# A change to a kernel

A Trainium2 kernel in raw Bass for eight cores. Each change is traced through the code before it is run; then its result is given, and at the end why.

## The inputs

From the reference program:

~~~python
kernel_name = 'mk_seq_postln_d2_jaxref_r8_5086c0'
~~~

The reference program's inputs, by name, type and shape, before any split over the cores:

~~~text
L0_attn_x: float32 [16, 256, 128]
L0_attn_log_A: float32 [128, 32]
L0_attn_B_w: float32 [32, 128]
L0_attn_B_b: float32 [32]
L0_attn_C_w: float32 [32, 128]
L0_attn_C_b: float32 [32]
L0_attn_D_skip: float32 [128]
L0_attn_dt_w: float32 [128, 128]
L0_attn_dt_b: float32 [128]
L0_ffn_w_freq_real: float32 [128, 128]
L0_ffn_w_freq_imag: float32 [128, 128]
L0_ffn_bias: float32 [128]
L1_attn_xk: float32 [4, 128, 128]
L1_attn_xv: float32 [4, 128, 128]
L1_attn_time_decay: float32 [128, 1]
L1_attn_time_first: float32 [128, 1]
L1_attn_time_mix_k: float32 [1, 1, 128]
L1_attn_time_mix_v: float32 [1, 1, 128]
L1_attn_time_mix_r: float32 [1, 1, 128]
L1_attn_Wk: float32 [128, 128]
L1_attn_Wv: float32 [128, 128]
L1_attn_Wr: float32 [128, 128]
L1_attn_Wo: float32 [128, 128]
L1_ffn_w_gate: float32 [352, 128]
L1_ffn_w_up: float32 [352, 128]
L1_ffn_w_down: float32 [128, 352]
~~~

## The kernel

This version passes the check below. Parts that the changes do not touch are left out, as marked.

~~~python
from contextlib import ExitStack
import numpy as np
import concourse.bass as bass
from concourse import mybir
F32 = mybir.dt.float32
BF16 = mybir.dt.bfloat16
I32 = mybir.dt.int32
ALU = mybir.AluOpType
ACT = mybir.ActivationFunctionType
AX = mybir.AxisListType
CORES = 8
P = 128
BATCH, SEQ = 16, 256
NSEQ = BATCH // CORES
T = NSEQ * SEQ
NT = T // P
TPS = SEQ // P
NST = 32
DL = P // NST
NG = P // DL
QD = P // 32
FF = 352
FCH = [(0, 128), (128, 128), (256, 96)]
NFT = len(FCH)
QB = 16
WGU = 2 * NFT * P
WQN = WGU + FF
LN_EPS = 1e-5
K_CLAMP, K_EPS = 60.0, 1e-8
EXP_MASK = 0x7F800000
X_STEPS = 9
LEAD = 3
HALF_DOWN = 1.0 - 2.0 ** -24
MAGIC = 1.5 * 2.0 ** 22
(V_DTB, V_BB, V_CB, V_D, V_DECAY, V_FIRST, V_MK, V_MV, V_MR, V_BIAS, V_LOGA) = range(11)
NV = V_LOGA + NG
F_DT, F_ID4 = NV, NV + P
F_X = F_ID4 + 32
(W_B, W_C, W_ID, W_FR, W_FI, W_COS, W_SIN, W_NSIN, W_K, W_V, W_R, W_O, W_CEN, W_G) = range(14)
NW = W_CEN + 1
(C_LAM0, C_FIRST, C_LAM, C_EPS, C_D1, C_1MK, C_1MV, C_1MR) = range(8)
NGL = NG // QD
NF, NM = 2, 6
NB, NH = 4, 8
ITEMS = [((g, g + 1), s) for s in range(NSEQ) for g in range(0, NG, 2)]
NI = len(ITEMS)
N0 = NI // NSEQ
BATCHES = [[i, i + 1] for i in range(0, NI, 2)]
BATCH_OF = [b for b, items in enumerate(BATCHES) for _ in items]
B0 = BATCH_OF[N0 - 1] + 1
RED_LAG = 5
VEC_READS = (NI - 1,)
READ_COUNT = [sum(j not in VEC_READS for j in range(i + 1)) for i in range(NI)]
READ_COUNT_V = [sum(j in VEC_READS for j in range(i + 1)) for i in range(NI)]
DT_BANK, U_BANK = (0, 1), (2, 3, 4)
Y_BANK = (5, 6)
NU_BANK = len(U_BANK)
Z_BANK, B_BC, C_BC = 1, 7, 4
PREP_BANK = 7
UNITS = [(0, 0, TPS)] + [(1, t, 1) for t in range(TPS)]
NU = len(UNITS)
TILES_TO = [s * TPS + t0 + n for s, t0, n in UNITS]
UNIT_OF = [u for u, (_, _, n) in enumerate(UNITS) for _ in range(n)]
A_BANK, B_BANK = (7, 0, 2), (4, 1, 3)
V_BANK, V_COL = (Y_BANK[0], A_BANK[1], A_BANK[2]), (0, SEQ, SEQ)
G_BANK, UP_BANK = (7, 4, 0, 2), (5, 6, 1, 3)
def build(nc, first_in, mats, wq_in, red_in, out):
    with ExitStack() as ctx:
        def sb(name, shape, dt=F32):
            return ctx.enter_context(nc.sbuf_tensor(name, shape, dt))
        def sem(name):
            return ctx.enter_context(nc.semaphore(name))
        def sems(name, n=NU):
            return [sem(f"{name}{i}") for i in range(n)]
        first = sb("first", [P, F_X + T])
        vec, w_dt, id4, xt = first[:, 0:NV], first[:, F_DT:F_DT + P], first[:, F_ID4:F_X], first[:, F_X:]
        mat = sb("mat", [P, NW + 1, P])
        ident = mat[:, W_ID, :]
        wq = sb("wq", [P, WQN])
        red = sb("red", [P, 60])
        idle = sb("idle", [P, T], BF16)
        cst = sb("cst", [P, 8])
        asc = sb("asc", [P, NG])
# ... lines 84 to 86 left out
        diag = sb("diag", [P, P])
        sel = sb("sel", [3 * 32, NGL, DL, NST], BF16)
        selp = sb("selp", [P, (NM - NF) // 2, QD, DL, NST], BF16)
        sel32 = sb("sel32", [P, QD, DL, NST])
        biasb = sb("biasb", [P, P])
        pq = sb("pq", [P, 2, P])
        mfftT = sb("mfftT", [P, P])
# ... lines 94 to 107 left out
        dtt = sb("dtt", [P, T])
        uu = sb("uu", [P, T])
        rest = sb("rest", [P, 2, T])
        part = sb("part", [P, 2, 3, T], BF16)
        du3 = sb("du3", [3 * 32, 2, QD, T], BF16)
        brep = sb("brep", [P, T])
        crep = sb("crep", [P, T])
# ... lines 115 to 117 left out
        def both(name, shape, dt=F32):
            return [sb(f"{name}{s}", shape, dt) for s in range(NSEQ)]
# ... lines 120 to 147 left out
        def tiles(name, shape, dt=F32):
            return [sb(f"{name}{t}", shape, dt) for t in range(NT)]
# ... lines 150 to 159 left out
        rs4 = tiles("rs4", [P, 1])
        yo = tiles("yo", [P, P])
        bank = [ctx.enter_context(nc.psum_tensor(f"bank{i}", [P, T], F32)) for i in range(8)]
        s_first = sem("x0_vecs_dt_loaded"); s_bc = sem("bc_weights_loaded"); s_x1 = sem("x1_loaded")
        s_id = sem("identity_loaded"); s_red = sem("reduction_loaded"); s_wq = sem("ffn_weights_loaded"); s_late = sem("late_mats_loaded")
        s_out = sem("out_stored")
        idle_ok = sem("idle_operand"); g_prep = sem("gpsimd_prep"); a_prep = sem("scalar_prep"); v_prep = sem("vector_prep")
        p_prep = sem("tensor_prep")
        sel_v = sem("selectors_vector"); selp_g = sem("selectors_by_part_gpsimd"); sel_g = sem("selectors_gpsimd"); w_steps = sem("weight_quant_vector"); w_pool = sem("weight_quant_gpsimd")
        z_mm = sem("dt_product"); b_mm = sem("b_product"); c_mm = sem("c_product")
        sp_abs = sem("softplus_scalar"); sp_pos = sem("softplus_positive"); dt_ok = sem("dt_ready")
        u_ok = sem("u_ready"); b_ok = sem("b_ready"); c_ok = sem("c_ready")
        hi_dt = sem("dt_parts_scalar"); hi_u = sem("u_parts_scalar")
        lo_dt = sem("dt_remainders"); lo_u = sem("u_remainders")
        moved = sem("parts_moved")
        dt_sp = sem("dt_spread"); u_sp = sem("u_spread"); decay_ok = sem("decay"); drive_ok = sem("drive")
# ... lines 176 to 193 left out
        def blocks(a):
            return a.rearrange("p (b e) -> p b e", e=QB)
        def spread(s):
            return s.unsqueeze(2).to_broadcast([P, s.shape[1], QB])
        def seqs(a):
            return a.rearrange("p (s t) -> p s t", s=NSEQ)
        def tile(a, i):
            return a[:, i * P:(i + 1) * P]
        def cols(u):
            _, t0, n = UNITS[u]
            return slice(t0 * P, (t0 + n) * P)
        def tiles_of(u):
            _, t0, n = UNITS[u]
            return range(t0, t0 + n)
        def seq_cols(s):
            return slice(s * SEQ, (s + 1) * SEQ)
        def slots(a, i):
            return a[:, seq_cols(ITEMS[i][1])].unsqueeze(1).to_broadcast([P, 2, SEQ])
        block = ctx.enter_context(nc.Block())
        prepared = {}
        @block.sync
        def _(sp):
            sp.dma_start(first[:, 0:F_X + SEQ], first_in[:, 0:F_X + SEQ]).then_inc(s_first, 16)
            sp.dma_start(ident, mats[:, W_ID, :]).then_inc(s_id, 16)
            sp.dma_start(mat[:, W_B:W_ID, :], mats[:, W_B:W_ID, :]).then_inc(s_bc, 16)
            sp.dma_start(first[:, F_X + SEQ:], first_in[:, F_X + SEQ:]).then_inc(s_x1, 16)
            sp.dma_start(red[:, :], red_in).then_inc(s_red, 16)
            sp.dma_start(wq[:, :], wq_in).then_inc(s_wq, 16)
            sp.dma_start(mat[:, W_FR:NW, :], mats[:, W_FR:NW, :]).then_inc(s_late, 16)
            for s in range(NSEQ):
                for j, (dt_done, u_done, n) in enumerate(((hi_dt, hi_u, 1), (hi_dt, hi_u, 2), (lo_dt, lo_u, 2))):
                    sp.wait_ge(dt_done, 2 * s + n)
                    sp.wait_ge(u_done, 2 * s + n)
                    for q in range(QD):
                        sp.dma_start(du3[32 * j:32 * j + 32, :, q, seq_cols(s)],
                                     part[32 * q:32 * q + 32, :, j, seq_cols(s)]).then_inc(moved, 16)
            for t in range(NT):
                sp.wait_ge(yo_ok[t], 1)
                sp.dma_start(out[t * P:(t + 1) * P, :], yo[t][:, :]).then_inc(s_out, 16)
            sp.wait_ge(s_out, 16 * NT)
        @block.gpsimd
        def _(pool):
            nc.gpsimd.memset(nhalf[:, :], -0.5).then_inc(g_prep, 1)
            nc.gpsimd.memset(zeros[:, :], 0.0).then_inc(g_prep, 1)
            for s in range(NSEQ):
                nc.gpsimd.memset(x2T[s][:, 0:1], 0.0).then_inc(g_prep, 1)
                nc.gpsimd.memset(sk[s][:, 0:1], 0.0).then_inc(g_prep, 1)
                nc.gpsimd.memset(skv[s][:, 0:1], 0.0).then_inc(g_prep, 1)
            for a in av:
                nc.gpsimd.memset(seqs(a[:, :])[:, :, 0:1], 0.0).then_inc(g_prep, 1)
            pool.wait_ge(s_first, 16)
            nc.gpsimd.tensor_copy(sel[:, :, :, :], id4[0:3 * 32, :].rearrange("p (g d) -> p g d", d=DL).unsqueeze(3)
                                  .to_broadcast([3 * 32, NGL, DL, NST])).then_inc(sel_g, 1)
            pool.wait_ge(s_id, 16)
            for j in range((NM - NF) // 2):
                nc.gpsimd.tensor_copy(selp[:, j, :, :, :], ident.rearrange("p (q d) -> p q d", q=QD)
                                      [:, :, DL * (j + 1):DL * (j + 2)].unsqueeze(3)
                                      .to_broadcast([P, QD, DL, NST])).then_inc(selp_g, 1)
            def lowest(s):
                c = seq_cols(s)
                for k, (hi, lo) in enumerate(((hi_dt, lo_dt), (hi_u, lo_u))):
                    pool.wait_ge(hi, 2 * s + 2)
                    pool.wait_ge(lo, 2 * s + 1)
                    nc.gpsimd.tensor_tensor(part[:, k, 2, c], rest[:, k, c], part[:, k, 1, c], ALU.subtract).then_inc(lo, 1)
            lowest(0)
            pool.wait_ge(c_ok, 1)
            def second_rest():
                c = seq_cols(1)
                for k, (whole, hi, lo) in enumerate(((dtt, hi_dt, lo_dt), (uu, hi_u, lo_u))):
                    pool.wait_ge(hi, 3)
                    nc.gpsimd.tensor_tensor(rest[:, k, c], whole[:, c], part[:, k, 0, c], ALU.subtract).then_inc(lo, 1)
            def second_dt_u():
                c = seq_cols(1)
                pool.wait_ge(sp_pos, 2)
                pool.wait_ge(sp_abs, 6)
                nc.gpsimd.tensor_tensor(dtt[:, c], pos[:, c], neg[:, c], ALU.add).then_inc(dt_ok, 1)
                pool.wait_ge(dt_ok, 2)
                pool.wait_ge(s_x1, 16)
                nc.gpsimd.tensor_tensor(uu[:, c], dtt[:, c], xt[:, c], ALU.mult).then_inc(u_ok, 1)
            def read(i):
                if i == N0:
                    pool.wait_ge(c_ok, 2)
                pool.wait_ge(state_ok, i + 1)
                if i >= NH:
                    pool.wait_ge(red_ok, BATCH_OF[i - NH] + 1)
                nc.gpsimd.tensor_tensor(seqs(pp[i % NH][:, :]), seqs(hh[i % NH][:, :]), slots(crep, i),
                                        ALU.mult).then_inc(read_g, 1)
            def rsqrt(i, u, squares, done):
                s, t0, n = UNITS[u]
                w = slice(t0, t0 + n)
                pool.wait_ge(squares, TILES_TO[u])
                nc.gpsimd.tensor_scalar(ve[s][:, i, w], ss[s][:, i, w], 1.0 / P, LN_EPS, ALU.mult, ALU.add).then_inc(done, 1)
                pool.wait_ge(done, 2 * u + 1)
                nc.gpsimd.tensor_tensor(rstd[s][:, i, w], ve[s][:, i, w], nhalf[:, w], ALU.pow).then_inc(done, 1)
            def numerator(u):
                s, c = UNITS[u][0], cols(u)
                pool.wait_ge(kve_ok, u + 1)
                pool.wait_ge(skv_ok, u + 1)
                nc.gpsimd.tensor_tensor(wkv[s][:, c], kve[s][:, c], skv[s][:, c], ALU.add).then_inc(wkv_ok, 1)
            def gated(u):
                s, c = UNITS[u][0], cols(u)
                pool.wait_ge(wkv_ok, u + 1)
                pool.wait_ge(th_ok, 2 * u + 2)
                nc.gpsimd.tensor_tensor(o1[s][:, c], th[s][:, c], wkv[s][:, c], ALU.mult).then_inc(o1_ok, 1)
            def normalise_h(t):
                pool.wait_ge(h_v[t], 4)
                nc.gpsimd.tensor_tensor(blocks(hn[t][:, :]), blocks(hv[t][:, :]), spread(hri[t][:, :]),
                                        ALU.mult).then_inc(h_g[t], 1)
            def requantise_h(t):
                pool.wait_ge(h_v[t], 7)
                nc.gpsimd.tensor_tensor(hn[t][:, :], hn[t][:, :], hp[t][:, :], ALU.subtract).then_inc(h_g[t], 1)
                pool.wait_ge(h_g[t], 2)
                nc.gpsimd.tensor_tensor(blocks(hv[t][:, :]), blocks(hn[t][:, :]), spread(hsc[t][:, :]),
                                        ALU.mult).then_inc(h_g[t], 1)
            def back_on_scales(begin, end):
                c, b = slice(begin, end), slice(begin // QB, end // QB)
                pool.wait_ge(w_steps, 6)
                nc.gpsimd.tensor_tensor(wn[:, c], wn[:, c], wp[:, c], ALU.subtract).then_inc(w_pool, 1)
                pool.wait_ge(w_pool, 4 if begin else 2)
# ... lines 313 to 359 left out
        def _(act):
            def step(ins, name):
                prepared[name] = len(prepared) + 1
                ins.then_inc(a_prep, 1)
            nc.scalar.preload_act_table_set("natural_log_exp_and_others")
            act.wait_ge(s_first, 16)
            step(nc.scalar.activation(asc[:, :], vec[:, V_LOGA:V_LOGA + NG], ACT.Exp), 'minus A')
            def softplus(s):
                c = seq_cols(s)
                z = bank[PREP_BANK if s else Z_BANK][:, 0:SEQ]
                act.wait_ge(z_mm, s + 1)
                nc.scalar.activation(neg[:, c], z, ACT.Abs, bias=vec[:, V_DTB:V_DTB + 1]).then_inc(sp_abs, 1)
                act.wait_ge(sp_abs, 3 * s + 1)
                nc.scalar.activation(neg[:, c], neg[:, c], ACT.Exp, scale=-1.0).then_inc(sp_abs, 1)
                act.wait_ge(sp_abs, 3 * s + 2)
                nc.scalar.activation(neg[:, c], neg[:, c], ACT.Ln, bias=1.0).then_inc(sp_abs, 1)
            softplus(0)
            act.wait_ge(a_prep, prepared['minus A'])
            step(nc.scalar.activation(asc[:, :], asc[:, :], ACT.Copy, scale=-1.0), 'A')
            def decay(i):
                act.wait_ge(dt_sp, i + 1)
                if i >= NB:
                    act.wait_ge(state_ok, i - NB + 1)
                a, dt = seqs(av[i % NB][:, :]), seqs(bank[DT_BANK[i % 2]][:, :])
                for k, g in enumerate(ITEMS[i][0]):
                    ins = nc.scalar.activation(a[:, k, 1:SEQ], dt[:, k, 1:SEQ], ACT.Exp, scale=asc[:, g:g + 1])
                ins.then_inc(decay_ok, 1)
            def split_high(s):
                c = seq_cols(s)
                act.wait_ge(dt_ok, s + 1)
                nc.scalar.activation(part[:, 0, 0, c], dtt[:, c], ACT.Copy).then_inc(hi_dt, 1)
                act.wait_ge(u_ok, s + 1)
                nc.scalar.activation(part[:, 1, 0, c], uu[:, c], ACT.Copy).then_inc(hi_u, 1)
            def split_middle(s):
                c = seq_cols(s)
                act.wait_ge(lo_dt, 2 * s + 1)
                nc.scalar.activation(part[:, 0, 1, c], rest[:, 0, c], ACT.Copy).then_inc(hi_dt, 1)
                act.wait_ge(lo_u, 2 * s + 1)
                nc.scalar.activation(part[:, 1, 1, c], rest[:, 1, c], ACT.Copy).then_inc(hi_u, 1)
            def second_b_c():
                c = seq_cols(1)
                act.wait_ge(c_mm, 2)
                nc.scalar.activation(brep[:, c], bank[PREP_BANK][:, 0:SEQ], ACT.Identity,
                                     bias=vec[:, V_BB:V_BB + 1]).then_inc(b_ok, 1)
                nc.scalar.activation(crep[:, c], bank[PREP_BANK][:, SEQ:T], ACT.Identity,
                                     bias=vec[:, V_CB:V_CB + 1]).then_inc(c_ok, 1)
            def prep(g):
                if g == 1:
                    step(nc.scalar.activation(cst[:, C_D1:C_D1 + 1], vec[:, V_D:V_D + 1], ACT.Identity, bias=1.0), 'd plus 1')
                    act.wait_ge(s_id, 16)
                    act.wait_ge(a_prep, prepared['d plus 1'])
                    step(nc.scalar.activation(diag[:, :], ident, ACT.Copy, scale=cst[:, C_D1:C_D1 + 1]), 'diag')
                if g == 2:
                    step(nc.scalar.activation(cst[:, C_LAM0:C_LAM0 + 1], vec[:, V_DECAY:V_DECAY + 1], ACT.Exp), 'decay')
                    step(nc.scalar.activation(cst[:, C_FIRST:C_FIRST + 1], vec[:, V_FIRST:V_FIRST + 1], ACT.Exp), 'first')
                    step(nc.scalar.activation(cst[:, C_1MK:C_1MR + 1], vec[:, V_MK:V_MR + 1], ACT.Identity, scale=-1.0, bias=1.0), '1 - mix')
                if g == 3:
                    softplus(1)
                if g == 6:
                    second_b_c()
                if g == 8:
                    act.wait_ge(a_prep, prepared['decay'])
                    step(nc.scalar.activation(cst[:, C_LAM:C_LAM + 1], cst[:, C_LAM0:C_LAM0 + 1], ACT.Exp, scale=-1.0), 'lam')
                    act.wait_ge(a_prep, prepared['lam'])
                    step(nc.scalar.activation(lam_row[:, :], zeros[:, :], ACT.Identity, bias=cst[:, C_LAM:C_LAM + 1]), 'lam row')
                    step(nc.scalar.activation(cst[:, C_EPS:C_EPS + 1], zeros[:, 0:1], ACT.Copy, bias=K_EPS), 'eps')
                    step(nc.scalar.activation(biasb[:, :], zeros[:, 0:P], ACT.Identity, bias=vec[:, V_BIAS:V_BIAS + 1]), 'bias')
                if g == 11:
                    act.wait_ge(p_prep, 1)
                    step(nc.scalar.activation(pq[:, :, :], bank[PREP_BANK][:, 0:2 * P].rearrange("p (a b) -> p a b", b=P),
                                              ACT.Copy, scale=1.0 / P), 'pq')
                if g == 13:
                    act.wait_ge(p_prep, 2)
                    step(nc.scalar.activation(mfftT[:, :], bank[PREP_BANK][:, 0:P], ACT.Copy), 'mfftT')
                if g == 15:
                    act.wait_ge(p_prep, 3)
                    step(nc.scalar.activation(mfftC[:, :], bank[PREP_BANK][:, 0:P], ACT.Copy), 'mfftC')
                if g == 17:
                    act.wait_ge(p_prep, 4)
                    step(nc.scalar.activation(mat[:, W_G, :], bank[PREP_BANK][:, 0:P], ACT.Copy), 'G')
                    step(nc.scalar.activation(cb_rep[:, :], bank[PREP_BANK][:, P:2 * P], ACT.Copy), 'cb')
                    step(nc.scalar.activation(woc[:, :], bank[PREP_BANK][:, 2 * P:3 * P], ACT.Copy, scale=0.5), 'woc')
                if 9 <= g < 12:
                    i = g - 9
                    if i == 0:
                        act.wait_ge(s_late, 16)
                    step(nc.scalar.activation(wmix[:, 2 * i, :], mat[:, W_K + i, :], ACT.Copy,
                                              scale=vec[:, V_MK + i:V_MK + i + 1]), f'mix {2 * i}')
                    step(nc.scalar.activation(wmix[:, 2 * i + 1, :], mat[:, W_K + i, :], ACT.Copy,
                                              scale=cst[:, C_1MK + i:C_1MK + i + 1]), f'mix {2 * i + 1}')
            def gate_up_weights():
                for o, b, name, n in ((wgT, UP_BANK[0], 'wgT', 5), (wuT, G_BANK[0], 'wuT', 6)):
                    act.wait_ge(p_prep, n)
                    step(nc.scalar.activation(o[:, :], bank[b][:, 0:FF], ACT.Copy), name)
            def down_weights():
                act.wait_ge(p_prep, 7)
                for j, (_, n) in enumerate(FCH):
                    step(nc.scalar.activation(wdT[0:n, j, :], bank[A_BANK[1]][0:n, j * P:(j + 1) * P], ACT.Copy), f'wdT {j}')
            def y_out(u):
                s, c = UNITS[u][0], cols(u)
                act.wait_ge(red_ok, (B0, len(BATCHES))[s])
                nc.scalar.activation(yT[s][:, c], bank[Y_BANK[s]][:, c], ACT.Copy).then_inc(y_sb, 1)
# ... lines 462 to 466 left out
            def squares1(u):
                act.wait_ge(l1_mm, u + 1)
                squares(0, u, lambda k, t: bank[A_BANK[u]][:, 2 * k * P:(2 * k + 1) * P], sq1)
            def squares2(u):
                act.wait_ge(zc_ok, TILES_TO[u])
                squares(1, u, lambda k, t: zc[UNITS[u][0]][:, t, :], sq2)
# ... lines 473 to 489 left out
            def gate(u):
# ... lines 491 to 493 left out
                act.wait_ge(th_ok, 2 * u + 1)
                nc.scalar.activation(th[s][:, c], th[s][:, c], ACT.Identity, bias=1.0).then_inc(th_ok, 1)
            def key_value_first(u):
                s, c = UNITS[u][0], cols(u)
                act.wait_ge(kv_ok, u + 1)
                nc.scalar.activation(kve[s][:, c], kv[s][:, c], ACT.Copy, scale=cst[:, C_FIRST:C_FIRST + 1]).then_inc(kve_ok, 1)
            def squares3(u):
                act.wait_ge(z3_mm, u + 1)
                squares(2, u, lambda k, t: tile(bank[A_BANK[u]][:, :], k), sq3)
# ... lines 503 to 512 left out
            def silu(t):
                act.wait_ge(gu_mm[t], 1)
                nc.scalar.activation(hg[t][:, :], bank[G_BANK[t]][:, 0:FF], ACT.Silu).then_inc(hg_ok[t], 1)
# ... lines 516 to 524 left out
            def out_rows(t):
                act.wait_ge(rs4_ok[t], 2)
                nc.scalar.activation(yo[t][:, :], bank[G_BANK[t]][:, 0:P], ACT.Copy, scale=rs4[t][:, :]).then_inc(yo_ok[t], 1)
            split_high(0)
            act.wait_ge(a_prep, prepared['A'])
            for i in range(NI):
                decay(i)
                if i == 0:
                    split_middle(0)
                if i == 7:
                    split_high(1)
                if i == 9:
                    split_middle(1)
# ... lines 538 to 596 left out
        @block.vector
        def _(dve):
            nc.vector.memset(idle[:, :], 0.0).then_inc(idle_ok, 1)
            dve.wait_ge(s_id, 16)
            nc.vector.tensor_copy(sel32[:, :, :, :], ident.rearrange("p (q d) -> p q d", q=QD)[:, :, 0:DL]
                                  .unsqueeze(3).to_broadcast([P, QD, DL, NST])).then_inc(sel_v, 1)
            dve.wait_ge(s_first, 16)
            def positive(s):
                c = seq_cols(s)
                dve.wait_ge(sp_abs, 3 * s + 1)
                nc.vector.tensor_scalar(pos[:, c], bank[PREP_BANK if s else Z_BANK][:, 0:SEQ], vec[:, V_DTB:V_DTB + 1], 0.0,
                                        ALU.add, ALU.max).then_inc(sp_pos, 1)
            def first_b():
                c = seq_cols(0)
                dve.wait_ge(b_mm, 1)
                nc.vector.tensor_scalar(brep[:, c], bank[B_BC][:, 0:SEQ], vec[:, V_BB:V_BB + 1], None,
                                        ALU.add).then_inc(b_ok, 1)
            def first_c():
                c = seq_cols(0)
                dve.wait_ge(c_mm, 1)
                nc.vector.tensor_scalar(crep[:, c], bank[C_BC][:, 0:SEQ], vec[:, V_CB:V_CB + 1], None,
                                        ALU.add).then_inc(c_ok, 1)
            def first_rest():
                c = seq_cols(0)
                for k, (whole, hi, lo) in enumerate(((dtt, hi_dt, lo_dt), (uu, hi_u, lo_u))):
                    dve.wait_ge(hi, 1)
                    nc.vector.tensor_tensor(rest[:, k, c], whole[:, c], part[:, k, 0, c], ALU.subtract).then_inc(lo, 1)
            def first_dt_u():
                c = seq_cols(0)
                dve.wait_ge(sp_pos, 1)
                dve.wait_ge(sp_abs, 3)
                nc.vector.tensor_tensor(dtt[:, c], pos[:, c], neg[:, c], ALU.add).then_inc(dt_ok, 1)
                dve.wait_ge(dt_ok, 1)
                nc.vector.tensor_tensor(uu[:, c], dtt[:, c], xt[:, c], ALU.mult).then_inc(u_ok, 1)
            def weight_scales():
                dve.wait_ge(s_wq, 16)
                nc.vector.tensor_reduce(wam[:, :], blocks(wq[:, :]), AX.X, ALU.max,
                                        apply_absolute_value=True).then_inc(w_steps, 1)
                dve.wait_ge(w_steps, 1)
                nc.vector.tensor_scalar(wsc[:, :], wam[:, :], 1.0 / 6.0, 1e-12, ALU.mult, ALU.max).then_inc(w_steps, 1)
                dve.wait_ge(w_steps, 2)
                nc.vector.reciprocal(wri[:, :], wsc[:, :]).then_inc(w_steps, 1)
            positive(0)
            first_b()
            first_dt_u()
            first_c()
            first_rest()
            def drive(i):
                if i == 0:
                    dve.wait_ge(b_ok, 1)
                if i == N0:
                    dve.wait_ge(b_ok, 2)
                dve.wait_ge(u_sp, i + 1)
                driven = seqs(bank[U_BANK[i % NU_BANK]][:, :])
                nc.vector.tensor_tensor(driven, driven, slots(brep, i), ALU.mult).then_inc(drive_ok, 1)
            def scan(i):
                dve.wait_ge(drive_ok, i + 1)
# ... lines 654 to 656 left out
                nc.vector.tensor_tensor_scan(hh[i % NH][:, :], av[i % NB][:, :], bank[U_BANK[i % NU_BANK]][:, :], 0.0,
                                             ALU.mult, ALU.add).then_inc(state_ok, 1)
            def read(i):
                dve.wait_ge(state_ok, i + 1)
                dve.wait_ge(c_ok, 1 if i < N0 else 2)
                if i >= NH:
                    dve.wait_ge(red_ok, BATCH_OF[i - NH] + 1)
                nc.vector.tensor_tensor(seqs(pp[i % NH][:, :]), seqs(hh[i % NH][:, :]), slots(crep, i),
                                        ALU.mult).then_inc(read_v, 1)
            def rounded_weights(step):
                if step == 0:
                    dve.wait_ge(w_pool, 1)
                    nc.vector.tensor_single_scalar(wp[:, :].bitcast(I32), wn[:, :].bitcast(I32), EXP_MASK,
                                                   ALU.bitwise_and).then_inc(w_steps, 1)
                if step == 1:
                    dve.wait_ge(w_steps, 4)
                    nc.vector.tensor_scalar(wp[:, :], wp[:, :], 1.0, MAGIC, ALU.max, ALU.mult).then_inc(w_steps, 1)
                if step == 2:
                    dve.wait_ge(w_steps, 5)
                    nc.vector.scalar_tensor_tensor(wn[:, :], wn[:, :], HALF_DOWN, wp[:, :], ALU.mult,
                                                   ALU.add).then_inc(w_steps, 1)
            def fourier_rows(u):
                s = UNITS[u][0]
# ... lines 680 to 696 left out
            def key_scan(u):
                dve.wait_ge(kc_ok, u + 1)
                decayed_sum(u, sk, kc, sk_ok)
# ... lines 700 to 705 left out
            def key_value_scan(u):
                dve.wait_ge(kv_ok, u + 1)
                decayed_sum(u, skv, kv, skv_ok)
# ... lines 709 to 779 left out
            def regrid_h(t):
                dve.wait_ge(h_v[t], 7)
                nc.vector.tensor_tensor(hn[t][:, :], hn[t][:, :], hp[t][:, :], ALU.subtract).then_inc(h_g[t], 1)
# ... lines 783 to 852 left out
        def _(pe):
            def mm(o, lhsT, rhs, start=True, stop=True, **kw):
                return nc.tensor.matmul(o, lhsT, rhs, start=start, stop=stop, **kw)
            pe.wait_ge(idle_ok, 1)
            for _ in range(11):
                mm(bank[Y_BANK[0]][:, 0:SEQ], idle[:, 0:P], idle[:, 0:SEQ])
            pe.wait_ge(s_first, 16)
            mm(bank[Z_BANK][:, 0:SEQ], w_dt, xt[:, seq_cols(0)]).then_inc(z_mm, 1)
            pe.wait_ge(s_bc, 16)
            mm(bank[B_BC][:, 0:SEQ], mat[:, W_B, :], xt[:, seq_cols(0)]).then_inc(b_mm, 1)
            mm(bank[C_BC][:, 0:SEQ], mat[:, W_C, :], xt[:, seq_cols(0)]).then_inc(c_mm, 1)
            def spread_to(o, i, src, each, stacked):
                groups, s = ITEMS[i]
                c = seq_cols(s)
                for k, g in enumerate(groups):
                    gl, q = divmod(g, QD)
                    to = o[:, k * SEQ:(k + 1) * SEQ]
                    if i < NF:
                        ins = mm(to, sel32[:, q, :, :].rearrange("p d n -> p (d n)"), src[:, c])
                    elif i < NM:
                        for j in range(3):
                            ins = mm(to, selp[:, gl - 1, q, :, :].rearrange("p d n -> p (d n)"), each[:, j, c], j == 0, j == 2)
                    else:
                        ins = mm(to, sel[:, gl, :, :].rearrange("p d n -> p (d n)"), stacked[:, q, c])
                return ins
            def spread_item(i):
                if i == 0:
                    pe.wait_ge(sel_v, 1)
                    pe.wait_ge(dt_ok, 1)
                if i == 1:
                    pe.wait_ge(sp_pos, 1)
                if i == NF:
                    for done in (hi_dt, hi_u, lo_dt, lo_u):
                        pe.wait_ge(done, 2)
                    pe.wait_ge(selp_g, (NM - NF) // 2)
                if i == NM:
                    pe.wait_ge(moved, 16 * 3 * QD)
                    pe.wait_ge(sel_g, 1)
                if i == N0:
                    pe.wait_ge(moved, 2 * 16 * 3 * QD)
                if i >= 2:
                    pe.wait_ge(decay_ok, i - 1)
                spread_to(bank[DT_BANK[i % 2]], i, dtt, part[:, 0, :, :], du3[:, 0, :, :]).then_inc(dt_sp, 1)
                if i == 0:
                    pe.wait_ge(u_ok, 1)
                if i == U_BANK.index(C_BC):
                    pe.wait_ge(c_ok, 1)
                if i >= NU_BANK:
                    pe.wait_ge(state_ok, i - NU_BANK + 1)
                spread_to(bank[U_BANK[i % NU_BANK]], i, uu, part[:, 1, :, :], du3[:, 1, :, :]).then_inc(u_sp, 1)
            def skip():
                pe.wait_ge(a_prep, prepared['diag'])
                pe.wait_ge(s_x1, 16)
                for s in range(NSEQ):
                    mm(bank[Y_BANK[s]][:, 0:SEQ], diag[:, :], xt[:, s * SEQ:(s + 1) * SEQ], True, False,
                       skip_group_check=True)
            def reduce_batch(b):
                last = BATCHES[b][-1]
                if b == 0:
                    pe.wait_ge(s_red, 16)
                pe.wait_ge(read_g, READ_COUNT[last])
                if READ_COUNT_V[last]:
                    pe.wait_ge(read_v, READ_COUNT_V[last])
                for i in BATCHES[b]:
                    groups, s = ITEMS[i]
                    for k, g in enumerate(groups):
                        gl, q = divmod(g, QD)
                        ins = mm(bank[Y_BANK[s]][32 * q:32 * q + 32, 0:SEQ], red[:, 28 - 4 * gl:60 - 4 * gl],
                                 pp[i % NH][:, k * SEQ:(k + 1) * SEQ], False, gl == NGL - 1, skip_group_check=True)
                ins.then_inc(red_ok, 1)
            def second_dt():
                pe.wait_ge(s_x1, 16)
                pe.wait_ge(b_ok, 1)
                mm(bank[PREP_BANK][:, 0:SEQ], w_dt, xt[:, seq_cols(1)]).then_inc(z_mm, 1)
            def second_b_c():
                pe.wait_ge(sp_abs, 4)
                pe.wait_ge(sp_pos, 2)
                mm(bank[PREP_BANK][:, 0:SEQ], mat[:, W_B, :], xt[:, seq_cols(1)]).then_inc(b_mm, 1)
                mm(bank[PREP_BANK][:, SEQ:T], mat[:, W_C, :], xt[:, seq_cols(1)]).then_inc(c_mm, 1)
            def weights(o, parts, by=ident):
                for at, n, src, m in parts:
                    ins = mm(o[0:n, at:at + m], src, by[0:m, 0:m])
                ins.then_inc(p_prep, 1)
            def prep(g):
                o = bank[PREP_BANK]
                if g == 2:
                    second_dt()
                if g == 5:
                    second_b_c()
                if g == 10:
                    pe.wait_ge(s_late, 16)
                    pe.wait_ge(s_id, 16)
                    pe.wait_ge(c_ok, 2)
                    mm(o[:, 0:P], mat[:, W_FR, :], mat[:, W_COS, :], True, False)
                    mm(o[:, 0:P], mat[:, W_FI, :], mat[:, W_SIN, :], False, True)
                    mm(o[:, P:2 * P], mat[:, W_FI, :], mat[:, W_COS, :], True, False)
                    mm(o[:, P:2 * P], mat[:, W_FR, :], mat[:, W_NSIN, :], False, True).then_inc(p_prep, 1)
                if g == 12:
                    pe.wait_ge(a_prep, prepared['pq'])
                    mm(o[:, 0:P], mat[:, W_COS, :], pq[:, 0, :], True, False)
                    mm(o[:, 0:P], mat[:, W_NSIN, :], pq[:, 1, :], False, False)
                    mm(o[:, 0:P], ident, ident, False, True).then_inc(p_prep, 1)
                if g == 14:
                    pe.wait_ge(a_prep, prepared['mfftT'])
                    mm(o[:, 0:P], mfftT[:, :], mat[:, W_CEN, :]).then_inc(p_prep, 1)
                if g == 16:
                    pe.wait_ge(a_prep, prepared['mfftC'])
                    mm(o[:, 0:P], mat[:, W_CEN, :], mfftC[:, :])
                    mm(o[:, P:2 * P], biasb[:, :], mat[:, W_CEN, :])
                    mm(o[:, 2 * P:3 * P], mat[:, W_O, :], mat[:, W_CEN, :]).then_inc(p_prep, 1)
            def gate_up_transposes():
                pe.wait_ge(w_pool, 3)
                pe.wait_ge(x3_ok, TILES_TO[0])
                weights(bank[UP_BANK[0]], [(f, P, wq[0:n, j * P:(j + 1) * P], n) for j, (f, n) in enumerate(FCH)])
                weights(bank[G_BANK[0]], [(f, P, wq[0:n, (NFT + j) * P:(NFT + j + 1) * P], n) for j, (f, n) in enumerate(FCH)])
            def down_transposes():
                pe.wait_ge(w_pool, 5)
                pe.wait_ge(x3_ok, TILES_TO[1])
                weights(bank[A_BANK[1]], [(j * P, n, wq[:, WGU + f:WGU + f + n], P) for j, (f, n) in enumerate(FCH)],
                        mat[:, W_CEN, :])
# ... lines 973 to 999 left out
            def gate_product(u):
                c = cols(u)
                product(2, bank[B_BANK[u]][:, 0:c.stop - c.start], u, r_mm)
            def keep_warm(n, b):
                for _ in range(n):
                    mm(bank[b][:, :], idle[:, 0:P], idle[:, :])
# ... lines 1006 to 1099 left out
def constants():
# ... lines 1101 to 1103 left out
    centre = np.eye(P) - 1.0 / P
    red = np.zeros((DL, NST, 60), np.float32)
    for dl in range(DL):
        red[dl, :, 28 + dl] = 1.0
    id4 = np.tile(np.eye(32, dtype=np.float32), (QD, 1))
    f = lambda a: a.astype(np.float32)
    return f(np.eye(P)), f(centre), f(cos), f(sin), f(-sin), id4, red.reshape(P, 60)
def layout(v):
    ident, centre, cos, sin, nsin, id4, red = constants()
    a = lambda n: np.asarray(v[n])
    col = lambda n: a(n).reshape(-1, 1)
    rep = lambda n: np.tile(a(n).reshape(-1, 1), (DL, 1))
    log_a = a("L0_attn_log_A").reshape(QD, NG // QD, DL, NST).transpose(2, 3, 1, 0).reshape(P, NG)
    vecs = np.concatenate([col("L0_attn_dt_b"), rep("L0_attn_B_b"), rep("L0_attn_C_b"), col("L0_attn_D_skip"),
                           col("L1_attn_time_decay"), col("L1_attn_time_first"), col("L1_attn_time_mix_k"),
                           col("L1_attn_time_mix_v"), col("L1_attn_time_mix_r"), col("L0_ffn_bias"), log_a], axis=1)
    slots = {W_ID: ident, W_B: np.tile(a("L0_attn_B_w").T, (1, DL)),
             W_C: np.tile(a("L0_attn_C_w").T, (1, DL)), W_CEN: centre,
             W_FR: a("L0_ffn_w_freq_real"), W_FI: a("L0_ffn_w_freq_imag"), W_COS: cos, W_SIN: sin, W_NSIN: nsin,
             W_K: a("L1_attn_Wk").T, W_V: a("L1_attn_Wv").T, W_R: a("L1_attn_Wr").T, W_O: a("L1_attn_Wo")}
    mats = np.stack([slots[i] for i in range(NW)], axis=1)
    wq = np.zeros((P, WQN), np.float32)
    for i, n in enumerate(("L1_ffn_w_gate", "L1_ffn_w_up")):
        for j, (f, m) in enumerate(FCH):
            wq[0:m, (i * NFT + j) * P:(i * NFT + j + 1) * P] = a(n)[f:f + m]
    wq[:, WGU:] = a("L1_ffn_w_down")
    return {"mats": mats, "wq": wq, "red": red}, np.concatenate([vecs, a("L0_attn_dt_w").T, id4], axis=1)
def kernel(**inputs):
    import concourse.bacc as bacc
    from concourse.bass_utils import run_bass_kernel_spmd
    nc = bacc.Bacc("TRN2", target_bir_lowering=False, num_devices=CORES)
    x = np.asarray(inputs["L0_attn_x"]).reshape(CORES, T, P)
    shared, vecs_dt = layout(inputs)
    maps = [{"in_" + n: np.ascontiguousarray(v) for n, v in dict(shared, first=np.concatenate([vecs_dt, x[c].T], axis=1)).items()}
            for c in range(CORES)]
    ins = {n: nc.dram_tensor(n, v.shape, mybir.dt.from_np(v.dtype), kind="ExternalInput").ap() for n, v in maps[0].items()}
    out = nc.dram_tensor("out_rows", (T, P), F32, kind="ExternalOutput").ap()
    build(nc, ins["in_first"], ins["in_mats"], ins["in_wq"], ins["in_red"], out)
    r = run_bass_kernel_spmd(nc, maps, core_ids=list(range(CORES)))
    return np.concatenate([r.results[c]["out_rows"] for c in range(CORES)]).reshape(BATCH, SEQ, P)
~~~

## The check

Each version is built for the chip and then run in the instruction-level simulator with its race detector on. The run must end, and the outputs must be finite and agree with the reference within bounds. A version can fail by a data race, a semaphore race, a deadlock, NaN or inf, wrong values, a read of memory that it has not written, or a refusal by the build. The simulator fills memory that was never written with NaN and refuses most reads of bytes that still belong to an earlier tile.

## Change 1, to the kernel above

~~~diff
--- before.py
+++ after.py
@@ -34,9 +34,15 @@
 MAGIC = 1.5 * 2.0 ** 22
 (V_DTB, V_BB, V_CB, V_D, V_DECAY, V_FIRST, V_MK, V_MV, V_MR, V_BIAS, V_LOGA) = range(11)
 NV = V_LOGA + NG
-F_DT, F_ID4 = NV, NV + P
-F_X = F_ID4 + 32
-(W_B, W_C, W_ID, W_FR, W_FI, W_COS, W_SIN, W_NSIN, W_K, W_V, W_R, W_O, W_CEN, W_G) = range(14)
+F_DT = NV
+F_ID4 = F_DT + P
+F_BC = F_ID4 + 32
+F_X = F_BC + 2 * NST
+F_RED = F_X + T
+F_ID = F_RED + 60
+F_END = F_ID + P
+F_SECOND = F_X + SEQ
+(W_FR, W_FI, W_COS, W_SIN, W_NSIN, W_K, W_V, W_R, W_O, W_CEN, W_G) = range(11)
 NW = W_CEN + 1
 (C_LAM0, C_FIRST, C_LAM, C_EPS, C_D1, C_1MK, C_1MV, C_1MR) = range(8)
 NGL = NG // QD
@@ -64,7 +70,7 @@
 A_BANK, B_BANK = (7, 0, 2), (4, 1, 3)
 V_BANK, V_COL = (Y_BANK[0], A_BANK[1], A_BANK[2]), (0, SEQ, SEQ)
 G_BANK, UP_BANK = (7, 4, 0, 2), (5, 6, 1, 3)
-def build(nc, first_in, mats, wq_in, red_in, out):
+def build(nc, first_in, mats, wq_in, out):
     with ExitStack() as ctx:
         def sb(name, shape, dt=F32):
             return ctx.enter_context(nc.sbuf_tensor(name, shape, dt))
@@ -72,12 +78,12 @@
             return ctx.enter_context(nc.semaphore(name))
         def sems(name, n=NU):
             return [sem(f"{name}{i}") for i in range(n)]
-        first = sb("first", [P, F_X + T])
-        vec, w_dt, id4, xt = first[:, 0:NV], first[:, F_DT:F_DT + P], first[:, F_ID4:F_X], first[:, F_X:]
+        first = sb("first", [P, F_END])
+        vec, w_dt, id4, w_bc = first[:, 0:NV], first[:, F_DT:F_DT + P], first[:, F_ID4:F_BC], first[:, F_BC:F_X]
+        xt, red, ident = first[:, F_X:F_RED], first[:, F_RED:F_ID], first[:, F_ID:F_END]
+        bc_rep = sb("bc_rep", [P, 2, DL, NST])
         mat = sb("mat", [P, NW + 1, P])
-        ident = mat[:, W_ID, :]
         wq = sb("wq", [P, WQN])
-        red = sb("red", [P, 60])
         idle = sb("idle", [P, T], BF16)
         cst = sb("cst", [P, 8])
         asc = sb("asc", [P, NG])
@@ -87,7 +93,7 @@
         diag = sb("diag", [P, P])
         sel = sb("sel", [3 * 32, NGL, DL, NST], BF16)
         selp = sb("selp", [P, (NM - NF) // 2, QD, DL, NST], BF16)
-        sel32 = sb("sel32", [P, QD, DL, NST])
+        sel32 = sb("sel32", [P, DL, NST])
         biasb = sb("biasb", [P, P])
         pq = sb("pq", [P, 2, P])
         mfftT = sb("mfftT", [P, P])
@@ -160,12 +166,11 @@
         rs4 = tiles("rs4", [P, 1])
         yo = tiles("yo", [P, P])
         bank = [ctx.enter_context(nc.psum_tensor(f"bank{i}", [P, T], F32)) for i in range(8)]
-        s_first = sem("x0_vecs_dt_loaded"); s_bc = sem("bc_weights_loaded"); s_x1 = sem("x1_loaded")
-        s_id = sem("identity_loaded"); s_red = sem("reduction_loaded"); s_wq = sem("ffn_weights_loaded"); s_late = sem("late_mats_loaded")
+        s_first = sem("x0_vecs_dt_bc_loaded"); s_second = sem("x1_reduction_identity_loaded"); s_wq = sem("ffn_weights_loaded"); s_late = sem("late_mats_loaded")
         s_out = sem("out_stored")
         idle_ok = sem("idle_operand"); g_prep = sem("gpsimd_prep"); a_prep = sem("scalar_prep"); v_prep = sem("vector_prep")
         p_prep = sem("tensor_prep")
-        sel_v = sem("selectors_vector"); selp_g = sem("selectors_by_part_gpsimd"); sel_g = sem("selectors_gpsimd"); w_steps = sem("weight_quant_vector"); w_pool = sem("weight_quant_gpsimd")
+        sel_v = sem("selectors_vector"); selp_v = sem("selectors_by_part"); bc_g = sem("bc_weights_repeated"); sel_g = sem("selectors_gpsimd"); w_steps = sem("weight_quant_vector"); w_pool = sem("weight_quant_gpsimd")
         z_mm = sem("dt_product"); b_mm = sem("b_product"); c_mm = sem("c_product")
         sp_abs = sem("softplus_scalar"); sp_pos = sem("softplus_positive"); dt_ok = sem("dt_ready")
         u_ok = sem("u_ready"); b_ok = sem("b_ready"); c_ok = sem("c_ready")
@@ -213,11 +218,8 @@
         prepared = {}
         @block.sync
         def _(sp):
-            sp.dma_start(first[:, 0:F_X + SEQ], first_in[:, 0:F_X + SEQ]).then_inc(s_first, 16)
-            sp.dma_start(ident, mats[:, W_ID, :]).then_inc(s_id, 16)
-            sp.dma_start(mat[:, W_B:W_ID, :], mats[:, W_B:W_ID, :]).then_inc(s_bc, 16)
-            sp.dma_start(first[:, F_X + SEQ:], first_in[:, F_X + SEQ:]).then_inc(s_x1, 16)
-            sp.dma_start(red[:, :], red_in).then_inc(s_red, 16)
+            sp.dma_start(first[:, 0:F_SECOND], first_in[:, 0:F_SECOND]).then_inc(s_first, 16)
+            sp.dma_start(first[:, F_SECOND:], first_in[:, F_SECOND:]).then_inc(s_second, 16)
             sp.dma_start(wq[:, :], wq_in).then_inc(s_wq, 16)
             sp.dma_start(mat[:, W_FR:NW, :], mats[:, W_FR:NW, :]).then_inc(s_late, 16)
             for s in range(NSEQ):
@@ -242,13 +244,10 @@
             for a in av:
                 nc.gpsimd.memset(seqs(a[:, :])[:, :, 0:1], 0.0).then_inc(g_prep, 1)
             pool.wait_ge(s_first, 16)
+            nc.gpsimd.tensor_copy(bc_rep[:, :, :, :], w_bc.rearrange("p (a n) -> p a n", a=2).unsqueeze(2)
+                                  .to_broadcast([P, 2, DL, NST])).then_inc(bc_g, 1)
             nc.gpsimd.tensor_copy(sel[:, :, :, :], id4[0:3 * 32, :].rearrange("p (g d) -> p g d", d=DL).unsqueeze(3)
                                   .to_broadcast([3 * 32, NGL, DL, NST])).then_inc(sel_g, 1)
-            pool.wait_ge(s_id, 16)
-            for j in range((NM - NF) // 2):
-                nc.gpsimd.tensor_copy(selp[:, j, :, :, :], ident.rearrange("p (q d) -> p q d", q=QD)
-                                      [:, :, DL * (j + 1):DL * (j + 2)].unsqueeze(3)
-                                      .to_broadcast([P, QD, DL, NST])).then_inc(selp_g, 1)
             def lowest(s):
                 c = seq_cols(s)
                 for k, (hi, lo) in enumerate(((hi_dt, lo_dt), (hi_u, lo_u))):
@@ -268,7 +267,7 @@
                 pool.wait_ge(sp_abs, 6)
                 nc.gpsimd.tensor_tensor(dtt[:, c], pos[:, c], neg[:, c], ALU.add).then_inc(dt_ok, 1)
                 pool.wait_ge(dt_ok, 2)
-                pool.wait_ge(s_x1, 16)
+                pool.wait_ge(s_second, 16)
                 nc.gpsimd.tensor_tensor(uu[:, c], dtt[:, c], xt[:, c], ALU.mult).then_inc(u_ok, 1)
             def read(i):
                 if i == N0:
@@ -396,6 +395,10 @@
                 nc.scalar.activation(part[:, 0, 1, c], rest[:, 0, c], ACT.Copy).then_inc(hi_dt, 1)
                 act.wait_ge(lo_u, 2 * s + 1)
                 nc.scalar.activation(part[:, 1, 1, c], rest[:, 1, c], ACT.Copy).then_inc(hi_u, 1)
+            def first_c():
+                act.wait_ge(c_mm, 1)
+                nc.scalar.activation(crep[:, seq_cols(0)], bank[C_BC][:, 0:SEQ], ACT.Identity,
+                                     bias=vec[:, V_CB:V_CB + 1]).then_inc(c_ok, 1)
             def second_b_c():
                 c = seq_cols(1)
                 act.wait_ge(c_mm, 2)
@@ -406,7 +409,7 @@
             def prep(g):
                 if g == 1:
                     step(nc.scalar.activation(cst[:, C_D1:C_D1 + 1], vec[:, V_D:V_D + 1], ACT.Identity, bias=1.0), 'd plus 1')
-                    act.wait_ge(s_id, 16)
+                    act.wait_ge(s_second, 16)
                     act.wait_ge(a_prep, prepared['d plus 1'])
                     step(nc.scalar.activation(diag[:, :], ident, ACT.Copy, scale=cst[:, C_D1:C_D1 + 1]), 'diag')
                 if g == 2:
@@ -531,6 +534,7 @@
                 decay(i)
                 if i == 0:
                     split_middle(0)
+                    first_c()
                 if i == 7:
                     split_high(1)
                 if i == 9:
@@ -597,10 +601,8 @@
         @block.vector
         def _(dve):
             nc.vector.memset(idle[:, :], 0.0).then_inc(idle_ok, 1)
-            dve.wait_ge(s_id, 16)
-            nc.vector.tensor_copy(sel32[:, :, :, :], ident.rearrange("p (q d) -> p q d", q=QD)[:, :, 0:DL]
-                                  .unsqueeze(3).to_broadcast([P, QD, DL, NST])).then_inc(sel_v, 1)
             dve.wait_ge(s_first, 16)
+            nc.vector.tensor_copy(sel32[:, :, :], id4[:, 0:DL].unsqueeze(2).to_broadcast([P, DL, NST])).then_inc(sel_v, 1)
             def positive(s):
                 c = seq_cols(s)
                 dve.wait_ge(sp_abs, 3 * s + 1)
@@ -611,16 +613,16 @@
                 dve.wait_ge(b_mm, 1)
                 nc.vector.tensor_scalar(brep[:, c], bank[B_BC][:, 0:SEQ], vec[:, V_BB:V_BB + 1], None,
                                         ALU.add).then_inc(b_ok, 1)
-            def first_c():
+            def first_rest(k, whole, hi, lo):
                 c = seq_cols(0)
-                dve.wait_ge(c_mm, 1)
-                nc.vector.tensor_scalar(crep[:, c], bank[C_BC][:, 0:SEQ], vec[:, V_CB:V_CB + 1], None,
-                                        ALU.add).then_inc(c_ok, 1)
-            def first_rest():
-                c = seq_cols(0)
-                for k, (whole, hi, lo) in enumerate(((dtt, hi_dt, lo_dt), (uu, hi_u, lo_u))):
-                    dve.wait_ge(hi, 1)
-                    nc.vector.tensor_tensor(rest[:, k, c], whole[:, c], part[:, k, 0, c], ALU.subtract).then_inc(lo, 1)
+                dve.wait_ge(hi, 1)
+                nc.vector.tensor_tensor(rest[:, k, c], whole[:, c], part[:, k, 0, c], ALU.subtract).then_inc(lo, 1)
+            def selectors_by_part():
+                dve.wait_ge(s_second, 16)
+                for j in range((NM - NF) // 2):
+                    nc.vector.tensor_copy(selp[:, j, :, :, :], ident.rearrange("p (q d) -> p q d", q=QD)
+                                          [:, :, DL * (j + 1):DL * (j + 2)].unsqueeze(3)
+                                          .to_broadcast([P, QD, DL, NST])).then_inc(selp_v, 1)
             def first_dt_u():
                 c = seq_cols(0)
                 dve.wait_ge(sp_pos, 1)
@@ -637,10 +639,11 @@
                 dve.wait_ge(w_steps, 2)
                 nc.vector.reciprocal(wri[:, :], wsc[:, :]).then_inc(w_steps, 1)
             positive(0)
+            first_dt_u()
+            first_rest(0, dtt, hi_dt, lo_dt)
             first_b()
-            first_dt_u()
-            first_c()
-            first_rest()
+            first_rest(1, uu, hi_u, lo_u)
+            selectors_by_part()
             def drive(i):
                 if i == 0:
                     dve.wait_ge(b_ok, 1)
@@ -858,9 +861,12 @@
                 mm(bank[Y_BANK[0]][:, 0:SEQ], idle[:, 0:P], idle[:, 0:SEQ])
             pe.wait_ge(s_first, 16)
             mm(bank[Z_BANK][:, 0:SEQ], w_dt, xt[:, seq_cols(0)]).then_inc(z_mm, 1)
-            pe.wait_ge(s_bc, 16)
-            mm(bank[B_BC][:, 0:SEQ], mat[:, W_B, :], xt[:, seq_cols(0)]).then_inc(b_mm, 1)
-            mm(bank[C_BC][:, 0:SEQ], mat[:, W_C, :], xt[:, seq_cols(0)]).then_inc(c_mm, 1)
+            w_b, w_c = (bc_rep[:, j, :, :].rearrange("p d n -> p (d n)") for j in range(2))
+            pe.wait_ge(bc_g, 1)
+            mm(bank[B_BC][:, 0:SEQ], w_b, xt[:, seq_cols(0)]).then_inc(b_mm, 1)
+            mm(bank[C_BC][:, 0:SEQ], w_c, xt[:, seq_cols(0)]).then_inc(c_mm, 1)
+            for _ in range(4):
+                mm(bank[Y_BANK[0]][:, :], idle[:, 0:P], idle[:, :])
             def spread_to(o, i, src, each, stacked):
                 groups, s = ITEMS[i]
                 c = seq_cols(s)
@@ -868,7 +874,8 @@
                     gl, q = divmod(g, QD)
                     to = o[:, k * SEQ:(k + 1) * SEQ]
                     if i < NF:
-                        ins = mm(to, sel32[:, q, :, :].rearrange("p d n -> p (d n)"), src[:, c])
+                        ins = mm(to, sel32[32 * q:32 * q + 32, :, :].rearrange("p d n -> p (d n)"),
+                                 src[32 * q:32 * q + 32, c])
                     elif i < NM:
                         for j in range(3):
                             ins = mm(to, selp[:, gl - 1, q, :, :].rearrange("p d n -> p (d n)"), each[:, j, c], j == 0, j == 2)
@@ -884,7 +891,7 @@
                 if i == NF:
                     for done in (hi_dt, hi_u, lo_dt, lo_u):
                         pe.wait_ge(done, 2)
-                    pe.wait_ge(selp_g, (NM - NF) // 2)
+                    pe.wait_ge(selp_v, (NM - NF) // 2)
                 if i == NM:
                     pe.wait_ge(moved, 16 * 3 * QD)
                     pe.wait_ge(sel_g, 1)
@@ -902,14 +909,14 @@
                 spread_to(bank[U_BANK[i % NU_BANK]], i, uu, part[:, 1, :, :], du3[:, 1, :, :]).then_inc(u_sp, 1)
             def skip():
                 pe.wait_ge(a_prep, prepared['diag'])
-                pe.wait_ge(s_x1, 16)
+                pe.wait_ge(s_second, 16)
                 for s in range(NSEQ):
                     mm(bank[Y_BANK[s]][:, 0:SEQ], diag[:, :], xt[:, s * SEQ:(s + 1) * SEQ], True, False,
                        skip_group_check=True)
             def reduce_batch(b):
                 last = BATCHES[b][-1]
                 if b == 0:
-                    pe.wait_ge(s_red, 16)
+                    pe.wait_ge(s_second, 16)
                 pe.wait_ge(read_g, READ_COUNT[last])
                 if READ_COUNT_V[last]:
                     pe.wait_ge(read_v, READ_COUNT_V[last])
@@ -921,14 +928,14 @@
                                  pp[i % NH][:, k * SEQ:(k + 1) * SEQ], False, gl == NGL - 1, skip_group_check=True)
                 ins.then_inc(red_ok, 1)
             def second_dt():
-                pe.wait_ge(s_x1, 16)
+                pe.wait_ge(s_second, 16)
                 pe.wait_ge(b_ok, 1)
                 mm(bank[PREP_BANK][:, 0:SEQ], w_dt, xt[:, seq_cols(1)]).then_inc(z_mm, 1)
             def second_b_c():
                 pe.wait_ge(sp_abs, 4)
                 pe.wait_ge(sp_pos, 2)
-                mm(bank[PREP_BANK][:, 0:SEQ], mat[:, W_B, :], xt[:, seq_cols(1)]).then_inc(b_mm, 1)
-                mm(bank[PREP_BANK][:, SEQ:T], mat[:, W_C, :], xt[:, seq_cols(1)]).then_inc(c_mm, 1)
+                mm(bank[PREP_BANK][:, 0:SEQ], w_b, xt[:, seq_cols(1)]).then_inc(b_mm, 1)
+                mm(bank[PREP_BANK][:, SEQ:T], w_c, xt[:, seq_cols(1)]).then_inc(c_mm, 1)
             def weights(o, parts, by=ident):
                 for at, n, src, m in parts:
                     ins = mm(o[0:n, at:at + m], src, by[0:m, 0:m])
@@ -941,7 +948,6 @@
                     second_b_c()
                 if g == 10:
                     pe.wait_ge(s_late, 16)
-                    pe.wait_ge(s_id, 16)
                     pe.wait_ge(c_ok, 2)
                     mm(o[:, 0:P], mat[:, W_FR, :], mat[:, W_COS, :], True, False)
                     mm(o[:, 0:P], mat[:, W_FI, :], mat[:, W_SIN, :], False, True)
@@ -1117,8 +1123,7 @@
     vecs = np.concatenate([col("L0_attn_dt_b"), rep("L0_attn_B_b"), rep("L0_attn_C_b"), col("L0_attn_D_skip"),
                            col("L1_attn_time_decay"), col("L1_attn_time_first"), col("L1_attn_time_mix_k"),
                            col("L1_attn_time_mix_v"), col("L1_attn_time_mix_r"), col("L0_ffn_bias"), log_a], axis=1)
-    slots = {W_ID: ident, W_B: np.tile(a("L0_attn_B_w").T, (1, DL)),
-             W_C: np.tile(a("L0_attn_C_w").T, (1, DL)), W_CEN: centre,
+    slots = {W_CEN: centre,
              W_FR: a("L0_ffn_w_freq_real"), W_FI: a("L0_ffn_w_freq_imag"), W_COS: cos, W_SIN: sin, W_NSIN: nsin,
              W_K: a("L1_attn_Wk").T, W_V: a("L1_attn_Wv").T, W_R: a("L1_attn_Wr").T, W_O: a("L1_attn_Wo")}
     mats = np.stack([slots[i] for i in range(NW)], axis=1)
@@ -1127,17 +1132,18 @@
         for j, (f, m) in enumerate(FCH):
             wq[0:m, (i * NFT + j) * P:(i * NFT + j + 1) * P] = a(n)[f:f + m]
     wq[:, WGU:] = a("L1_ffn_w_down")
-    return {"mats": mats, "wq": wq, "red": red}, np.concatenate([vecs, a("L0_attn_dt_w").T, id4], axis=1)
+    head = np.concatenate([vecs, a("L0_attn_dt_w").T, id4, a("L0_attn_B_w").T, a("L0_attn_C_w").T], axis=1)
+    return {"mats": mats, "wq": wq}, head, np.concatenate([red, ident], axis=1)
 def kernel(**inputs):
     import concourse.bacc as bacc
     from concourse.bass_utils import run_bass_kernel_spmd
     nc = bacc.Bacc("TRN2", target_bir_lowering=False, num_devices=CORES)
     x = np.asarray(inputs["L0_attn_x"]).reshape(CORES, T, P)
-    shared, vecs_dt = layout(inputs)
-    maps = [{"in_" + n: np.ascontiguousarray(v) for n, v in dict(shared, first=np.concatenate([vecs_dt, x[c].T], axis=1)).items()}
+    shared, head, tail = layout(inputs)
+    maps = [{"in_" + n: np.ascontiguousarray(v) for n, v in dict(shared, first=np.concatenate([head, x[c].T, tail], axis=1)).items()}
             for c in range(CORES)]
     ins = {n: nc.dram_tensor(n, v.shape, mybir.dt.from_np(v.dtype), kind="ExternalInput").ap() for n, v in maps[0].items()}
     out = nc.dram_tensor("out_rows", (T, P), F32, kind="ExternalOutput").ap()
-    build(nc, ins["in_first"], ins["in_mats"], ins["in_wq"], ins["in_red"], out)
+    build(nc, ins["in_first"], ins["in_mats"], ins["in_wq"], out)
     r = run_bass_kernel_spmd(nc, maps, core_ids=list(range(CORES)))
     return np.concatenate([r.results[c]["out_rows"] for c in range(CORES)]).reshape(BATCH, SEQ, P)
~~~

### Trace

1. Hunks in the diff's order.
   - Constants: `first` gains B/C weights, `red` and `ident`; the W_ indices are renumbered.
   - `build` signature and buffers: `red_in` goes; `ident` and `red` become slices of `first`; `bc_rep` is new; `sel32` shrinks to [P, DL, NST].
   - Semaphores: `s_second` replaces `s_id`, `s_x1` and `s_red`; `s_bc` goes; `bc_g` is new; `selp_v` replaces `selp_g`.
   - SP: two loads of `first` replace five loads.
   - Pool: builds `bc_rep`, no longer `selp`; `second_dt_u` waits on `s_second`.
   - ACT: new `first_c` after `split_middle(0)`; `diag` waits on `s_second`.
   - DVE: `sel32` from `id4`; `first_c` removed; `first_rest` split; `selectors_by_part` added; calls reordered.
   - PE: `w_b`/`w_c` from `bc_rep`, four fillers into bank 5, 32-partition operands for `i < NF`, waits renamed, `s_id` wait at g == 10 dropped.
   - Host: `layout` and `kernel` follow.

2. Layout. NST = 32, DL = 4, NG = 32, so NV = 10 + 32 = 42. F_DT = 42, F_ID4 = 170, F_BC = 202, F_X = 266, F_RED = 778, F_ID = 838, F_END = 966. On the host, `head` is 42 + 128 + 32 + 32 + 32 = 266 columns, x adds 512, and `tail` adds 60 + 128: 966. `F_SECOND` = 522, so the first load holds all vectors, w_dt, id4, B/C and sequence 0. NW = 10; `mats` stacks ten slots and `mat` keeps slot 10 for `W_G`. The numbers agree.

3. `bc_rep`. `w_bc.rearrange("p (a n) -> p a n", a=2).unsqueeze(2)` broadcast to [P, 2, 4, 32] repeats 32 columns four times, which equals the old `np.tile(..., (1, DL))`. Pool copies SBUF to SBUF, after `s_first`. PE waits for `bc_g` 1 before reading. The later `second_b_c` is behind that wait on the same queue. Closed.

4. Does some reader of `ident`, `red` or x1 lose its wait? ACT `diag` waits for `s_second`; Pool `uu` for sequence 1 waits; DVE `selectors_by_part` waits. PE reads `red` in `reduce_batch(0)` after the wait. PE reads `ident` at g == 12, and `second_dt` at g == 2 has already waited for `s_second`, so the dropped g == 10 wait costs nothing; that block itself reads only `mat` slots behind `s_late`. DVE reads `id4` for `sel32` after `s_first`.

5. Does the reordering deadlock? ACT runs softplus(0), which needs only z_mm. DVE runs `positive(0)`, `first_dt_u` (sp_abs 3), then `first_rest(0)` needing hi_dt 1, which ACT gives in `split_high(0)` after dt_ok 1. `first_b` needs b_mm, which PE gives after Pool's `bc_g`; Pool reaches that with no wait but `s_first`. `first_rest(1)` needs hi_u 1. Meanwhile PE item 0 needs sel_v, dt_ok and u_ok, all present; this frees ACT `decay(0)`, then `split_middle(0)` on lo_dt 1 and lo_u 1, then `first_c` on c_mm 1. PE item 2 needs hi counts 2 from ACT, lo counts 2 from Pool's `lowest(0)`, and selp_v 2 from DVE before any `drive`. No engine waits on a later instruction of its own chain. No cycle.

6. Are counts ambiguous? `c_ok` 1 now comes from ACT `first_c`, and 2 from ACT `second_b_c`, in one queue. lo_dt 1 is DVE, 2 is Pool after waiting for 1, as before. `b_ok` is DVE then ACT; ACT's increment needs c_mm 2, whose PE product follows `second_dt`, which waits b_ok 1. Ordered.

7. Banks around the moved reads. `bank[C_BC]` = 4 is next written as a u spread at i = 2, which waits c_ok 1; ACT's read is complete then. Bank 1 (Z) is rewritten at i = 1 after sp_pos 1, and ACT's Abs finished before dt_ok 1, awaited at i = 0. Bank 7 is rewritten by `second_dt` after b_ok 1. The four fillers write bank 5, full width; the preceding eleven went there too, and the printed first consumer is behind `skip`, which starts afresh. Same full-array PE rows, so queue order covers them.

8. The selector. Old: `sel32[p, q, d, n] = ident[p, 32q + d]`. New: `id4[p, d]` is 1 where p % 32 = d, and the slice `32q:32q+32` keeps just that block. For items 0 and 1 the groups are 0..3, so gl = 0 and q = 0..3, and row 32q + d is selected by both versions. Values agree. Start partitions 0, 32, 64, 96 are legal tile rows.

9. But what did the slice do to the PE array? Before, each product used K = 128, all rows. Now `sel32[32 * q:32 * q + 32, :, :]` with `src[32 * q:32 * q + 32, c]` occupies only row tile q. For item 0, `spread_to(bank[0], 0, ...)` issues k = 0 on rows 0-31 into `o[:, 0:256]`, then immediately k = 1 on rows 32-63 into `o[:, 256:512]`. Both outputs span all 128 partitions of bank 0: T = 512 fp32 is exactly one 2 KiB bank. Nothing stands between them; `.then_inc(dt_sp, 1)` sits on the last only.

10. Does PE queue order close it? The Trainium skill, on the tensor engine, has products in distinct row groups running concurrently, starting about 4 ns apart. Its PSUM page says different row tiles cannot access one bank at the same time, that software must synchronise them, and that disjoint columns of the same bank × quadrant still collide; the row-tile pair raises the error at four or more fp32 columns. Here each product has 256 columns. In-order start and completion do not prevent the overlap in between. No printed line closes it.

11. Repetition. Item 0's u spread does the same in bank 2 with q = 0, 1; item 1 does it in banks 1 and 3 with q = 2, 3. From i = 2, `selp` uses all 128 rows and each bank returns to a single row placement; from i = 6, `sel` uses rows 0-95 for both groups, so they share a placement.
    `reduce_batch` varies q only in output partitions, hence column tiles, with K = 128; that is allowed in one bank.

12. Remaining lines: `red` and `ident` as slices support the same slicing; omitted helpers such as time_mix and squares are not judged. `selp` written by DVE as bf16 in SBUF is legal.

13. Weighing. Semaphores, layout and values all hold. One fault remains: unsynchronised writes of different row tiles into bank 0, then 2, 1 and 3, present from the first spread on every schedule. It should be reported as a PSUM bank conflict; the uncertainty is whether the detector models row-tile concurrency. The forecast is a race.

Verdict before the run: it fails with a data race (chance of passing: 39 in 100).

### Result

The version failed with a data race.

~~~text
PsumBankConflict: PSUM bank conflict (core 0): PE WRITE(bank0) and the earlier PE WRITE(bank0) both use PSUM bank 0, partitions 0-31, and nothing orders them: the earlier instruction is PE instruction #19 and engine PE is only synchronized with PE instructions through #12. PSUM collision: two Tensor Engine matmuls from different row tiles (stationary operands at SBUF partitions 0 and 32, tiling mode 32x128) write the same PSUM bank quadrant (partitions 0-127 and 0-127) without ordering. The PE array runs different row tiles of one tiling mode concurrently; on trn2 this is NRT error 1004 (PSUM_COLLISION) at 4 or more fp32 columns per matmul and silently wrong sums at 1-2 columns.
Prior Instruction I-1076 :  PE Matmult wait:S[dt_ready]>=1 out=[dt.float32@bank0_set:[[512, 128], [1, 256]]] in=[dt.float32@dtt_set:[[512, 32], [1, 256]], dt.float32@sel32_set:[[128, 32], [1, 128]]] start_tensor_calc=True stop_tensor_calc=True tile_size=(32, 128) tile_position=(0, 0) 
Current Instruction I-1077 :  PE Matmult out=[dt.float32@bank0_set+256:[[512, 128], [1, 256]]] in=[dt.float32@dtt_set+16384:[[512, 32], [1, 256]], dt.float32@sel32_set+4096:[[128, 32], [1, 128]]] start_tensor_calc=True stop_tensor_calc=True tile_size=(32, 128) tile_position=(32, 0)  update:S[dt_spread]++1
~~~

## Trying a fix

Steps 9 to 11 already found this fault. The message's I-1076 and I-1077 are item 0's two 256-column products into bank 0, at row tiles 0 and 32. A completion wait must separate k = 0 from k = 1 in all four affected spreads.

~~~diff
--- before.py
+++ after.py
@@ -170,5 +170,5 @@
         s_out = sem("out_stored")
         idle_ok = sem("idle_operand"); g_prep = sem("gpsimd_prep"); a_prep = sem("scalar_prep"); v_prep = sem("vector_prep")
-        p_prep = sem("tensor_prep")
+        p_prep = sem("tensor_prep"); row_mm = sem("row_tile_product")
         sel_v = sem("selectors_vector"); selp_v = sem("selectors_by_part"); bc_g = sem("bc_weights_repeated"); sel_g = sem("selectors_gpsimd"); w_steps = sem("weight_quant_vector"); w_pool = sem("weight_quant_gpsimd")
         z_mm = sem("dt_product"); b_mm = sem("b_product"); c_mm = sem("c_product")
@@ -868,4 +868,5 @@
             for _ in range(4):
                 mm(bank[Y_BANK[0]][:, :], idle[:, 0:P], idle[:, :])
+            row_tiles = []
             def spread_to(o, i, src, each, stacked):
                 groups, s = ITEMS[i]
@@ -875,6 +876,11 @@
                     to = o[:, k * SEQ:(k + 1) * SEQ]
                     if i < NF:
+                        if k:
+                            pe.wait_ge(row_mm, len(row_tiles))
                         ins = mm(to, sel32[32 * q:32 * q + 32, :, :].rearrange("p d n -> p (d n)"),
                                  src[32 * q:32 * q + 32, c])
+                        if not k:
+                            row_tiles.append(ins)
+                            ins.then_inc(row_mm, 1)
                     elif i < NM:
                         for j in range(3):
~~~

The first product of each pair raises `row_mm` on completion, and the second waits for counts 1 to 4 in turn, covering banks 0, 2, 1 and 3. Each wait follows its own increment on PE, so it adds no cycle. The patch adds one semaphore, while change 1 released several. `dt_sp` and `u_sp` stay on the last product. The main risk is another fault that the early stop hid, possibly through a left-out line. Chance of passing: 87 in 100.

The patched version passed the check.

The run confirms that the patched version passes the whole check, though it was not run on a chip. The patch cures the fault: each pair's second product now starts after its first has completed. It gives up the overlap of the two row tiles and keeps the short selector. No run tested the waits for banks 2, 1 and 3 alone. "change 1 released several" is a net two semaphores: four removed, `s_second` and `bc_g` added.

## Why change 1 failed

The deciding rule is on the Trainium skill's PSUM page: different row tiles of one tiling mode may not write the same bank and quadrant at once, and software must order them. Before the change, `sel32[:, q, :, :]` and `src[:, c]` gave the products of items 0 and 1 all 128 rows and one placement, so queue order was enough. That page records error 1004 at four or more columns, so the fault is not only the simulator's; this kernel was not run on a chip.

The trace in hindsight. The forecast of a race was right. Steps 9 and 10 decided it, and both hold. Step 11's banks 2, 1 and 3 follow from the same lines, but the failing run stopped at bank 0, and the patched version orders all four pairs together. The doubt in step 13, whether the detector models row tiles, is settled: it does. The patched version's pass agrees with its statement that semaphores, layout and values hold. Step 7 rests on left-out lines for bank 5's later use.

To carry over. When a change narrows a matmul's contraction to a row tile of the PE array, here 32 partitions, check whether products in different row tiles of one tiling mode write the same quadrant of one PSUM bank with no wait or explicit drain that orders them; neither queue order nor separate columns protect them.
